# A change to a kernel

A Trainium2 kernel in raw Bass. Each change is traced through the code before it is run; then its result is given, and at the end why.

## The inputs

From the reference program:

~~~python
kernel_name = 'mk_adj_ffn_d1_adj_r2_54eb05'
~~~

The reference program's inputs, by name, type and shape:

~~~text
x: float32 [1354, 256]
adj: float32 [1354, 1354]
L0_gnn_Wq: float32 [256, 2048]
L0_gnn_Wk: float32 [256, 2048]
L0_gnn_Wv: float32 [256, 2048]
L0_gnn_Wout: float32 [2048, 256]
L0_ffn_Wg: float32 [256, 8]
L0_ffn_bg: float32 [8]
L0_ffn_W1: float32 [8, 256, 1024]
L0_ffn_b1: float32 [8, 1024]
L0_ffn_W2: float32 [8, 1024, 256]
L0_ffn_b2: float32 [8, 256]
~~~

## The kernel

This version passes the check below. Parts that the changes do not touch are left out, as marked.

~~~python
from contextlib import ExitStack
import concourse.bass as bass
from concourse import mybir
ALU = mybir.AluOpType
ACT = mybir.ActivationFunctionType
AX = mybir.AxisListType
F32 = mybir.dt.float32
F16 = mybir.dt.float16
I32 = mybir.dt.int32
U32 = mybir.dt.uint32
P = 128
N = 1354
D = 256
H = 8
E = 8
FF = 1024
DT = D // P
FT = FF // P
T = (N + P - 1) // P
# ... lines 20 to 24 left out
BLOCKS = (2 * N + E * (P - 1)) // P
# ... lines 26 to 35 left out
XR, YR = 4, 4
QUADS = (BLOCKS - 1) // 4
GROUPS = 15
EPS = 1e-5
# ... lines 40 to 42 left out
S_V = 2.0 ** 8
# ... lines 44 to 47 left out
S_ACC = S_V
# ... lines 49 to 52 left out
assert BLOCKS == 4 * QUADS + 1 and PG[2][1] == 4
MASKED = -1.0e6
FLOOR = 1.5 * 2.0 ** 30
EARLY = 6
BATCHES = ((0, 3), (3, EARLY), (EARLY, 8), (8, T - 1), (T - 1, T))
# ... lines 58 to 65 left out
def build(nc, x, xp, adj, Wq, Wk, Wv, Wout, Wg, bg, W1, b1, W2, b2, out, w_split, yn_rows):
    with ExitStack() as ctx:
# ... lines 68 to 140 left out
        w1_or_yn = f.take(2 * 2048 + XR * 2 * D, F16)
        w1_lo = w1_or_yn[:, 0:2 * 2048].rearrange("p (j f n) -> p j f n", j=2, f=DT)
        last_hT = w1_lo[:, 1, :, :].rearrange("p f n -> p (f n)").rearrange("p (s f n) -> p s f n", s=2, f=FT)
        xb = w1_or_yn[:, 2 * 2048:].rearrange("p (j n) -> p j n", j=XR)
# ... lines 145 to 154 left out
        we = f.take(E * 8192, F16).rearrange("p (e n) -> p e n", e=E)
        w1_s = [we[:, :, 2048 * s:2048 * (s + 1)].rearrange("p e (f n) -> p e f n", f=DT) for s in range(2)]
        w2_s = [we[:, :, 4096 + 2048 * s:4096 + 2048 * (s + 1)].rearrange("p e (f n) -> p e f n", f=FT)
# ... lines 158 to 162 left out
        xT = f.take(2 * 2 * D, F16).rearrange("p (r s f n) -> p r s f n", r=2, s=2, f=DT)
        block_hot = f.take(2 * T * BLOCKS, F16).rearrange("p (k t j) -> p k t j", k=2, t=T)
        block_id = f.take(2 * T * BLOCKS, F16).rearrange("p (k t j) -> p k t j", k=2, t=T)
# ... lines 166 to 176 left out
        jb_i = f.take(BLOCKS + 1, I32)
        jb_f = f.take(BLOCKS + 1, F16)
# ... lines 179 to 201 left out
        block_gate = f.take(2 * 2 * T * BLOCKS, F16).rearrange("p (s k t j) -> p s k t j", s=2, k=2, t=T)
        spare = f.take(BLOCKS, F32)
        token = f.take(BLOCKS, U32)
        slot_gate = f.take(BLOCKS, F32)
        jcmp = f.take((BLOCKS + 1) * E, F32).rearrange("p (j e) -> p j e", e=E)
        jexp = f.take(BLOCKS + 1, F32)
# ... lines 208 to 219 left out
        GLOG = ((0, 3, 7), (3, EARLY, 4), (EARLY, T - 1, 7), (T - 1, T, 4))
# ... lines 221 to 224 left out
        token_ps, gate_ps = ps[:, 4, 0:BLOCKS], ps[:, 5, 0:BLOCKS]
        names = """jexp_step base_step place_step rows_step gate_step ends_step newton2_step newton_step consts_ready x_tail_zero xp_loaded x_loaded b1_loaded xmean_set half_set xvar_done guess_done rstd_done
# ... lines 227 to 232 left out
            yn_early yn_late yn_out ynsp_hi ynsp_lo ynT_done ynT_ready gate_in wg_hi wg_lo gates_done glog_ready top8_ready idx_ready idxf_ready gap_ready expgap_ready
# ... lines 234 to 238 left out
            base_scale_ready base_bias_ready base_ready base_stored b2_loaded experts_ready ex_T ex_x ex_w ex_h gelu_done ex_h_hi ex_h_lo ex_o
# ... lines 240 to 243 left out
        x_in = [sem(f"x_in{r}") for r in range(XR)]
        x_turned = [sem(f"x_turned{r}") for r in range(2)]
        expert_loaded = [sem(f"expert_loaded{e}") for e in range(E)]
# ... lines 247 to 291 left out
        def _(sp):
# ... lines 293 to 358 left out
                    sp.dma_start(acc[:, 0:T - 1, :], xp[0:(T - 1) * P, :].rearrange("(t p) d -> p t d", p=P)).then_inc(s["xp_loaded"], 16)
                    sp.wait_ge(s["x_tail_zero"], 1)
                    sp.dma_start(acc[0:TAIL, T - 1, :], xp[(T - 1) * P:N, :]).then_inc(s["xp_loaded"], 16)
                    sp.wait_ge(s["w_lo"], ROOM)
                sp.dma_start(bias[:, a:b, :], adj[a * P:b * P, :].rearrange("(t p) n -> p t n", p=P)).then_inc(adj_in[k], 16)
            sp.wait_ge(s["tail_zero"], 1)
            sp.dma_start(bias[0:TAIL, T - 1, :], adj[(T - 1) * P:N, :]).then_inc(adj_in[3], 16)
            sp.wait_ge(s["prob_pad"], 1)
            piece = 0
            for h in range(H - 1):
                for t in range(T):
                    turn(h, t)
                    if t == 7:
                        rows_turn(h + 1)
                    if t == 8 and h < H - 2:
                        rows_in(h + 2)
                    if t == 5 and h > 0:
                        expert_piece(piece)
                        piece += 1
                wout(h + 1)
                for _ in range(min(4, 4 * E - piece)):
                    expert_piece(piece)
                    piece += 1
            assert piece == 4 * E
            def expert_in(e):
                sp.dma_start(we[:, e, :].rearrange("p (k n) -> p k n", k=4), w_split[e * P:(e + 1) * P, :, :]).then_inc(expert_loaded[e], 16)
            def experts_in(es):
                for e in es:
                    sp.wait_ge(expert_loaded[e], 16)
                    sp.sem_inc(s["experts_ready"], 1)
            h = H - 1
            def row_turn(t):
                sp.wait_ge(s["ynsp_lo"], t + 1)
                sp.dma_start_transpose(ynT[:, t, :, :, :].rearrange("p s f n -> p (s f) n"),
                                       ynsp[:, t, :, :].rearrange("p s d -> p (s d)")).then_inc(y_turned[t // 3], 16)
            sp.wait_ge(s["proj_done"], GROUPS * h + 12)
            for t in range(T):
                turn(h, t)
                if t == 0:
                    sp.wait_ge(s["logits_done"], T * h + 1)
                    expert_in(0)
                if t == 2:
                    sp.wait_ge(s["piece_stored"], 16 * 4 * E)
                    sp.dma_start(wg_sb, Wg.rearrange("(f p) e -> p f e", p=P)).then_inc(s["gate_in"], 16)
                    sp.dma_start(bgbc, bg.partition_broadcast(P)).then_inc(s["gate_in"], 16)
                    sp.dma_start(b2bc, b2.partition_broadcast(P)).then_inc(s["b2_loaded"], 16)
                if t == 6:
                    row_turn(0)
                if t == 7:
                    row_turn(1)
                    row_turn(2)
# ... lines 410 to 442 stand in the diff
            gp = nc.gpsimd
            gp.memset(ident[:], 0.0).then_inc(s["consts_ready"], 1)
            pool.wait_ge(s["consts_ready"], 1)
            gp.affine_select(out=ident[:], in_=ident[:], compare_op=ALU.not_equal, fill=1.0, base=0,
                             pattern=[[-1, P]], channel_multiplier=1).then_inc(s["consts_ready"], 1)
            pool.wait_ge(s["consts_ready"], 2)
            gp.tensor_scalar(ident16[:], ident[:], 1.0, None, ALU.mult).then_inc(s["consts_ready"], 1)
            gp.memset(wscale[:], S_W).then_inc(s["consts_ready"], 1)
            gp.memset(zero[:], 0.0).then_inc(s["consts_ready"], 1)
            def rows_guess(h):
                pool.wait_ge(s["xvar_done"], h + 1)
                gp.tensor_tensor(xrstd[:], xvar[:], minus_half[:, 0:2], ALU.pow).then_inc(s["guess_done"], 1)
            gp.memset(minus_half[:], -0.5).then_inc(s["half_set"], 1)
            pool.wait_ge(s["half_set"], 1)
            gp.memset(prow[:, 1, N + REST:NP], 0.0).then_inc(s["prob_pad"], 1)
            gp.memset(qT[:, :, :, N:QW], 0.0).then_inc(s["pads_ready"], 1)
            gp.memset(vT[:, :, :, N:QW], 0.0).then_inc(s["pads_ready"], 1)
            rows_guess(0)
            pool.wait_ge(s["w_lo"], ROOM)
            gp.memset(bias[:, T - 1, :], 0.0).then_inc(s["tail_zero"], 1)
            rows_guess(1)
            pool.wait_ge(s["masks_ready"], T)
            pool.wait_ge(s["consts_ready"], 5)
            gp.memset(pool_credit[:], 0.0).then_inc(s["stage_free"], 2)
            def split_piece(n):
                e, q = n // 4, n % 4
                src = stage[:, q % 2, :]
                pool.wait_ge(s[f"piece_loaded{q % 2}"], 16 * (n // 2) + 16)
                gp.tensor_tensor(src, src, wscale[:].to_broadcast([P, 1024]), ALU.mult).then_inc(s["piece_scaled"], 1)
                pool.wait_ge(s["piece_scaled"], n + 1)
                gp.tensor_tensor(split_out[:, 0, :], src, zero[:].to_broadcast([P, 1024]), ALU.add).then_inc(s["piece_hi"], 1)
                pool.wait_ge(s["piece_hi"], n + 1)
                gp.tensor_tensor(split_out[:, 1, :], src, split_out[:, 0, :], ALU.subtract).then_inc(s["stage_free"], 1)
                pool.wait_ge(s["stage_free"], n + 3)
                a, c = 2 * (q // 2), (q % 2) * 1024
                gp.dma_start(w_split[e * P:(e + 1) * P, a:a + 2, c:c + 1024], split_out).then_inc(s["piece_stored"], 16)
                pool.wait_ge(s["piece_stored"], 16 * n + 16)
            piece = 0
            for h in range(H - 1):
                if h > 0:
                    rows_guess(h + 1)
                    split_piece(piece)
                    piece += 1
                for _ in range(min(4, 4 * E - piece)):
                    split_piece(piece)
                    piece += 1
            assert piece == 4 * E
            pool.wait_ge(s["piece_stored"], 16 * 4 * E)
            gp.iota(iota_i, pattern=[[1, P]], base=0, channel_multiplier=0).then_inc(s["route_ints"], 1)
            gp.iota(jb_i, pattern=[[P, BLOCKS + 1]], base=0, channel_multiplier=0).then_inc(s["route_ints"], 1)
            gp.iota(ids_i[:, 0:T], pattern=[[P, T]], base=1, channel_multiplier=1).then_inc(s["route_ints"], 1)
# ... lines 494 to 510 left out
            for n, (a, b) in enumerate(((0, 3), (3, EARLY))):
# ... lines 512 to 514 left out
            for t in range(T):
                pool.wait_ge(s["ynsp_lo"], t + 1)
                rows = ynsp[:, t, :, :].rearrange("p s d -> p (s d)")
                gp.dma_start(yn_rows[t * P:(t + 1) * P, :], rows).then_inc(s["yn_out"], 16)
                if t == 0:
                    gp.dma_start(yn_rows[NP:N + P, :], rows[0:N + P - NP, :]).then_inc(s["yn_out"], 16)
            def gather(j):
                gp.indirect_dma_start(xb[:, j % XR, :], None, yn_rows[:, :],
                                      bass.IndirectOffsetOnAxis(ap=token[:, j:j + 1], axis=0)).then_inc(x_in[j % XR], 16)
            pool.wait_ge(s["spare_ready"], 2)
            pool.wait_ge(s["yn_out"], 16 * (T + 1))
            for j in range(XR):
                gather(j)
            for j in range(BLOCKS):
                if j + XR < BLOCKS:
                    if j < 2:
                        pool.wait_ge(s["ex_T"], j + 1)
                    else:
                        pool.wait_ge(x_turned[j % 2], 16 * (j // 2))
                    pool.wait_ge(x_in[j % XR], 16 * (j // XR + 1))
                    gather(j + XR)
# ... lines 536 to 543 left out
        def _(act):
            A = nc.scalar
            def copy(dst, src, scale):
                return A.activation(dst, src, ACT.Copy, scale=scale)
# ... lines 548 to 561 left out
            def probs(h, t):
# ... lines 563 to 566 left out
                A.activation(prob[:, 0:N], logits, ACT.Exp, bias=shift[:], scale=1.0 / HALF,
                             accum_out=col(sums, t)).then_inc(s["exp_done"], 1)
            def probs_hi(h, t):
# ... lines 570 to 578 left out
                A.activation(prow[:, 0, 0:N], prob[:, 0:N], act_to, scale=scale)
                A.activation(prow[:, 0, N:NP], prob[:, NP - P:N - REST], act_to, scale=scale).then_inc(s["p_hi"], 1)
# ... lines 581 to 588 left out
            def row_scaled(t):
# ... lines 590 to 592 left out
                A.activation(yn[:, t % 2, :], acc[:, t, :], ACT.Identity, bias=col(rbias, t), scale=col(rstd, t)).then_inc(s["yn_early"], 1)
            def row_hi(t):
                act.wait_ge(s["rbias_ready"], batch_of(t))
                A.activation(ynsp[:, t, 0, :], acc[:, t, :], ACT.Identity, bias=col(rbias, t), scale=col(rstd, t)).then_inc(s["ynsp_hi"], 1)
            def row_base(t):
                act.wait_ge(s["base_scale_ready"], batch_of(t))
                act.wait_ge(s["base_bias_ready"], batch_of(t))
                if t < T - 1:
                    act.wait_ge(s["yn_early"], t + 1)
                else:
                    act.wait_ge(s["yn_late"], 1)
                act.wait_ge(s["ynsp_hi"], t + 1)
                A.activation(acc[:, t, :], acc[:, t, :], ACT.Identity, bias=col(base_bias, t), scale=col(base_scale, t)).then_inc(s["base_ready"], 1)
            def row_T_out(t):
                act.wait_ge(s["ynT_done"], t - EARLY + 1)
                if t >= 8:
                    act.wait_ge(s["gates_done"], t - 7)
                copy(ynT[:, t % 8, :, :, :].rearrange("p s f n -> p (s f n)"), ynT_ps[t - EARLY], 1.0).then_inc(s["ynT_ready"], 1)
            def root(n, a, b):
                act.wait_ge(s["var2_done"], n)
                A.activation(std[:, a:b], std[:, a:b], ACT.Sqrt, scale=1.0 / (S_X * S_X)).then_inc(s["std2_done"], 1)
            def head(h, first=False, last=False):
# ... lines 615 to 620 left out
                        weights_hi(range(k + 3, k + 5))
                act.wait_ge(s["wo_loaded"], 16 * h + 16)
                copy(wo_s[:, 0, :, :], wo_in, S_W).then_inc(s["wo_hi"], 1)
                for k in range(8, 12):
                    group(h, k)
                group(h, 12)
                probs(h, 0)
                for k in range(13, GROUPS):
                    group(h, k)
                probs_hi(h, 0)
                for t in range(1, T if last else T - 1):
                    probs(h, t)
                    probs_hi(h, t)
                    if first and t == 2:
                        act.wait_ge(s["xp_loaded"], 32)
                        copy(acc[:, :, :], acc[:, :, :], S_ACC).then_inc(s["acc_done"], 1)
                    if t == 6 and not last:
                        rows_hi(h + 1)
                    if last and t == 6:
                        act.wait_ge(s["gate_in"], 32)
                        copy(wg_s[:, 0, :, :], wg_sb, S_W).then_inc(s["wg_hi"], 1)
                    if last and t == 6:
                        for k in range(3):
                            row_scaled(k)
                            row_hi(k)
                    if last and t == 8:
                        for k in range(3):
                            row_base(k)
                    if last and t == 9:
                        for k in range(3, EARLY - 1):
                            row_scaled(k)
                            row_hi(k)
            act.wait_ge(s["consts_ready"], 5)
            A.activation(act_dummy[:, 0:1], zero[:], ACT.Exp)
            weights_hi(range(2))
            rows_hi(0)
            weights_hi(range(2, 4))
            head(0, first=True)
            for h in range(1, H - 1):
                head(h)
            head(H - 1, last=True)
            row_scaled(EARLY - 1)
            row_hi(EARLY - 1)
            A.activation(act_dummy[:, 1:2], zero[:], ACT.Sqrt)
            root(3, 6, 8)
            for t in range(6, 8):
                row_scaled(t)
                row_hi(t)
            for t in range(3, EARLY):
                row_base(t)
            root(4, 8, 10)
# ... lines 672 to 685 stand in the diff
            act.wait_ge(s["gap_ready"], 1)
            A.activation(expgap, gap, ACT.Exp).then_inc(s["expgap_ready"], 1)
            A.activation(act_dummy[:, 2:3], zero[:], ACT.Gelu)
            def gelu(j, e):
                for ft in range(FT):
                    if ft % 4 == 0:
                        act.wait_ge(s["ex_h"], 2 * j + ft // 4 + 1)
                        act.wait_ge(s["ex_h_lo"], 2 * j + ft // 4 + 1)
                    last = A.activation(hid[:, ft * P:(ft + 1) * P], flat[:, 512 * H_BANK + ft * P:512 * H_BANK + (ft + 1) * P],
# ... lines 695 to 702 stand in the diff
                for u in range(4):
# ... lines 704 to 709 stand in the diff
            def row_stats(tag, t):
                return V.bn_stats(stats[:, t, :], acc[:, t, :]).then_inc(s["stats%s_done" % tag], 1)
            def row_vars(tag, a, b, eps):
                dve.wait_ge(s["stats%s_done" % tag], b)
                for t in range(a, b):
                    V.bn_aggr(meanvar[:, t, :], stats[:, t, :]).then_inc(s["meanvar%s_done" % tag], 1)
                dve.wait_ge(s["meanvar%s_done" % tag], b)
                V.tensor_scalar(std[:, a:b], meanvar[:, a:b, 1], eps, None, ALU.add).then_inc(s["var%s_done" % tag], 1)
            def rows_var(h):
                dve.wait_ge(s["x_loaded"], 32 * (h + 1))
                for t, k in HROWS:
                    V.bn_stats(xstats[0:k, t, :], xh[0:k, t, :]).then_inc(s["rows_step"], 1)
                dve.wait_ge(s["rows_step"], 4 * h + 2)
                for t, k in HROWS:
                    V.bn_aggr(xmeanvar[0:k, t, :], xstats[0:k, t, :]).then_inc(s["rows_step"], 1)
                dve.wait_ge(s["rows_step"], 4 * h + 4)
                V.tensor_scalar(xvar[:], xmeanvar[:, :, 1], EPS, None, ALU.add).then_inc(s["xvar_done"], 1)
            def rows_scale(h):
                dve.wait_ge(s["xvar_done"], h + 1)
                dve.wait_ge(s["guess_done"], h + 1)
                V.tensor_tensor(xhalf[:], xrstd[:], xrstd[:], ALU.mult).then_inc(s["newton_step"], 1)
                dve.wait_ge(s["newton_step"], 3 * h + 1)
                V.tensor_tensor(xhalf[:], xhalf[:], xvar[:], ALU.mult).then_inc(s["newton_step"], 1)
                dve.wait_ge(s["newton_step"], 3 * h + 2)
                V.tensor_scalar(xhalf[:], xhalf[:], -0.5, 1.5, ALU.mult, ALU.add).then_inc(s["newton_step"], 1)
                dve.wait_ge(s["newton_step"], 3 * h + 3)
                V.tensor_tensor(xrstd[:], xrstd[:], xhalf[:], ALU.mult).then_inc(s["rstd_done"], 1)
            def rows_normal(h):
                dve.wait_ge(s["rstd_done"], h + 1)
                for t, k in HROWS:
                    V.tensor_scalar(xh[0:k, t, :], xh[0:k, t, :], xmeanvar[0:k, t, 0:1], xrstd[0:k, t:t + 1], ALU.subtract, ALU.mult
                                    ).then_inc(s["xn_ready"], 1)
            def rows_lo(h):
                dve.wait_ge(s["xT_hi"], h + 1)
                if h > 0:
                    for t, k in XS_ROWS:
                        last = V.scalar_tensor_tensor(xsp[0:k, t, 1, :], xh[0:k, t, :], S_X, xsp[0:k, t, 0, :], ALU.mult, ALU.subtract)
                    last.then_inc(s["xs_lo"], 1)
                    return
                V.scalar_tensor_tensor(xnT[:, 1, :, 0:HR], xT_ps, S_X, xnT[:, 0, :, 0:HR], ALU.mult, ALU.subtract).then_inc(s["xT_lo"], 1)
            V.memset(xh[32:64, 1, :], 0.0).then_inc(s["xmean_set"], 1)
            V.memset(accT[:], 0.0).then_inc(s["xmean_set"], 1)
            V.memset(xmeanvar[:], 1.0).then_inc(s["xmean_set"], 1)
            V.memset(acc[:, T - 1, :], 0.0).then_inc(s["x_tail_zero"], 1)
            dve.wait_ge(s["xmean_set"], 3)
            rows_var(0)
            rows_scale(0)
            rows_normal(0)
            def weights_lo(chunks):
                for c in chunks:
                    dve.wait_ge(s["w_hi"], c + 1)
# ... lines 761 to 800 left out
            def gather_rows(h, t):
                i = h * T + t
                V.reciprocal(recip[:], col(sums, t)).then_inc(s["recip_ready"], 1)
                n = h * (T - 2) + t + 1
                dve.wait_ge(s["recip_ready"], n)
                V.tensor_scalar(norm[:], col(rowmax, t), 0.5 * HALF * MASKED, recip[:], ALU.is_gt, ALU.mult).then_inc(s["norm_ready"], 1)
                dve.wait_ge(s["norm_ready"], n)
                dve.wait_ge(s["av_done"], i + 1)
                if i == 0:
                    dve.wait_ge(s["acc_done"], 1)
                V.scalar_tensor_tensor(acc[:, t, :], ps[:, (LAST_O_BANK[t] if h == H - 1 else O_BANK[t % 2]), 0:D], norm[:], acc[:, t, :], ALU.mult, ALU.add).then_inc(s["acc_done"], 1)
            def mask_part(t):
                dve.wait_ge(adj_in[[a <= t < b for a, b in ADJ].index(True)], 16)
                if t == 0:
                    dve.wait_ge(s["w_lo"], 12)
                if t >= 2:
                    dve.wait_ge(s["masks_ready"], t - 1)
                V.tensor_scalar(masked[t % 2], bias[:, t, :], 0.0, S_LOGIT * MASKED, ALU.is_equal, ALU.mult).then_inc(s["masks_made"], 1)
                dve.wait_ge(s["masks_made"], t + 1)
                V.scalar_tensor_tensor(bias[:, t, :], bias[:, t, :], S_LOGIT / HALF, masked[t % 2], ALU.mult, ALU.add).then_inc(s["masks_ready"], 1)
# ... lines 821 to 836 left out
            def ln_base(n, a, b):
                V.tensor_scalar(base_scale[:, a:b], rstd[:, a:b], 1.0 / S_X, 1.0 / S_ACC, ALU.mult, ALU.add).then_inc(s["base_scale_ready"], 1)
# ... lines 839 to 865 left out
                dve.wait_ge(s["idxf_ready"], n)
                for k in range(2):
                    V.tensor_tensor(one[:, k, a:b, :], iota_f[:, 0:E].unsqueeze(1).to_broadcast([P, b - a, E]),
                                    idxf[:, a:b, k:k + 1].to_broadcast([P, b - a, E]), ALU.is_equal).then_inc(s["onehot_ready"], 1)
                dve.wait_ge(s["onehot_ready"], 2 * n)
                V.tensor_tensor(chosen[:, a:b, :], one[:, 0, a:b, :], one[:, 1, a:b, :], ALU.add).then_inc(s["chosen_ready"], 1)
            def place(n, a, b, ranks):
                dve.wait_ge(s["rank_done"], n)
                V.tensor_tensor(pick[:, :, a:b, :], one[:, :, a:b, :], ranks.unsqueeze(1).to_broadcast([P, 2, b - a, E]), ALU.mult).then_inc(s["place_step"], 1)
                dve.wait_ge(s["place_step"], 2 * n - 1)
                V.tensor_reduce(rankp[:, :, a:b], pick[:, :, a:b, :], AX.X, ALU.add).then_inc(s["place_step"], 1)
                dve.wait_ge(s["place_step"], 2 * n)
                V.tensor_scalar(floor[:, :, a:b], rankp[:, :, a:b], 0.5 - P // 2, FLOOR, ALU.add, ALU.add).then_inc(s["floor_ready"], 1)
                dve.wait_ge(s["floor_ready"], n)
                V.tensor_scalar(block_e[:, :, a:b], floor[:, :, a:b], FLOOR, None, ALU.subtract).then_inc(s["block_e_ready"], 1)
                V.scalar_tensor_tensor(neg_row[:, :, a:b], floor[:, :, a:b], FLOOR, rankp[:, :, a:b], ALU.subtract, ALU.subtract).then_inc(s["neg_row_ready"], 1)
            def rows_hot(n, k, a, b):
                dve.wait_ge(s["neg_row_ready"], n)
                for t in range(a, b):
                    V.tensor_scalar(row_hot[:, k, t, :], iota_n, neg_row[:, k, t:t + 1], None, ALU.is_equal).then_inc(s["row_hot_ready"], 1)
            def group(h, k):
                dve.wait_ge(s["proj_hi"], GROUPS * h + k + 1)
                hi, src, scale = group_io(k, 0)
                lo, _, _ = group_io(k, 1)
                if k == GROUPS - 1:
                    V.scalar_tensor_tensor(vo_low, src[:, 3, :], scale, hi[:, 3, :], ALU.mult, ALU.subtract)
                    hi, lo, src = hi[:, 0:3, :], lo[:, 0:3, :], src[:, 0:3, :]
                V.scalar_tensor_tensor(lo, src, scale, hi, ALU.mult, ALU.subtract).then_inc(s["proj_lo"], 1)
            def stats2(t):
                dve.wait_ge(s["acc_done"], T * (H - 1) + t + 2)
                row_stats("2", t)
            def head(h, first=False, last=False):
                group(h, 0)
                group(h, 1)
                if not first:
                    gather_rows(h - 1, T - 3)
                else:
                    weights_lo(range(4, 6))
                group(h, 2)
                group(h, 3)
                if not first:
                    probs_lo(h - 1, T - 1)
                else:
                    weights_lo(range(6, 8))
                    dve.wait_ge(s["b1_done"], 1)
                    V.tensor_copy(b1T[:], ps[:, 6, 0:E * FT]).then_inc(s["b1_ready"], 1)
                group(h, 4)
                group(h, 5)
                if first:
                    weights_lo(range(8, 10))
                group(h, 6)
# ... lines 917 to 945 stand in the diff
                        row_lo(3 * (t // 3) - 6)
                        row_lo(3 * (t // 3) - 5)
                    if t == 3 and not last:
                        rows_var(h + 1)
                    if t == 5 and not last:
                        rows_scale(h + 1)
                        rows_normal(h + 1)
                    if t >= LAG:
                        gather_rows(h, t - LAG)
                        if last:
                            stats2(t - LAG)
                    if not last and t >= T - 2:
                        pair_scale(h, t)
                    if last and t == 6:
                        fold_pair()
                    if last and t in (6, 9):
                        n = t // 3 - 1
                        ln_newton(n, 3 * n - 3, 3 * n)
                        ln_bias(n, 3 * n - 3, 3 * n)
                        ln_base(n, 3 * n - 3, 3 * n)
                    if last and t == 7:
                        row_lo(2)
                    if t == 7 and not last:
                        rows_lo(h + 1)
                    if last and t == 8:
                        dve.wait_ge(s["wg_hi"], 1)
                        V.scalar_tensor_tensor(wg_s[:, 1, :, :], wg_sb, S_W, wg_s[:, 0, :, :], ALU.mult, ALU.subtract).then_inc(s["wg_lo"], 1)
                if last:
                    row_vars("2", 6, 8, EPS * S_ACC * S_ACC)
                    gather_rows(h, T - 3)
                    stats2(T - 3)
                    probs_lo(h, T - 1)
                    row_lo(EARLY - 1)
                    ln_root(3, 6, 8)
                    ln_bias(3, 6, 8)
                    top_two(0)
                    row_lo(6)
                    row_lo(7)
                    gather_rows(h, T - 2)
                    stats2(T - 2)
                    row_vars("2", 8, 10, EPS * S_ACC * S_ACC)
# ... lines 987 to 998 stand in the diff
                    top_two(1)
                    row_lo(T - 1)
                    top_two(2)
                    choose(1, 0, T - 1)
                    ln_base(5, T - 1, T)
                    top_two(3)
                    choose(2, T - 1, T)
            V.memset(dve_credit[:, 0:1], 0.0).then_inc(s["wo_free"], 1)
            weights_lo(range(2))
            rows_lo(0)
            weights_lo(range(2, 4))
            head(0, first=True)
            for h in range(1, H - 1):
                head(h)
            head(H - 1, last=True)
            place(1, 0, T - 1, rank)
            place(2, T - 1, T, rank_last[:, 0:1, :])
            V.tensor_scalar(padc, rank_last[:, 1, :], P // 2 - 0.5, FLOOR, ALU.add, ALU.add).then_inc(s["ends_step"], 1)
            dve.wait_ge(s["ends_step"], 1)
            V.tensor_scalar(padf, padc, FLOOR, None, ALU.subtract).then_inc(s["ends_step"], 1)
            dve.wait_ge(s["ends_step"], 2)
            V.tensor_tensor_scan(ends, onesr, padf, 0.0, ALU.mult, ALU.add).then_inc(s["ends_step"], 1)
            dve.wait_ge(s["ends_step"], 3)
            V.tensor_tensor(base, ends, padf, ALU.subtract).then_inc(s["ends_step"], 1)
            dve.wait_ge(s["ends_step"], 4)
            dve.wait_ge(s["place_step"], 4)
            V.tensor_tensor(pick, one, base.unsqueeze(1).unsqueeze(1).to_broadcast([P, 2, T, E]), ALU.mult).then_inc(s["base_step"], 1)
            dve.wait_ge(s["base_step"], 1)
            V.tensor_reduce(basep, pick, AX.X, ALU.add).then_inc(s["base_step"], 1)
            dve.wait_ge(s["base_step"], 2)
            dve.wait_ge(s["block_e_ready"], 2)
            V.tensor_tensor(blockf, basep, block_e, ALU.add).then_inc(s["blockf_ready"], 1)
            dve.wait_ge(s["blockf_ready"], 1)
            for k in range(2):
                V.tensor_tensor(block_hot[:, k, :, :], jb_f[:, 0:BLOCKS].unsqueeze(1).to_broadcast([P, T, BLOCKS]),
                                blockf[:, k, :].unsqueeze(2).to_broadcast([P, T, BLOCKS]), ALU.is_equal).then_inc(s["block_hot_ready"], 1)
                dve.wait_ge(s["block_hot_ready"], k + 1)
                V.tensor_tensor(block_id[:, k, :, :], block_hot[:, k, :, :], ids[:, 0:T].unsqueeze(2).to_broadcast([P, T, BLOCKS]),
                                ALU.mult).then_inc(s["block_id_ready"], 1)
            for k in range(2):
                rows_hot(2, k, 0, T)
            V.tensor_tensor(gap, top8[:, :, 1], top8[:, :, 0], ALU.subtract).then_inc(s["gap_ready"], 1)
            dve.wait_ge(s["token_done"], 1)
            V.scalar_tensor_tensor(spare, token_ps, 0.0, ids[:, T:T + 1].to_broadcast([P, BLOCKS]), ALU.is_equal, ALU.mult
                                   ).then_inc(s["spare_ready"], 1)
            dve.wait_ge(s["spare_ready"], 1)
            V.scalar_tensor_tensor(token, token_ps, -1.0, spare, ALU.add, ALU.add).then_inc(s["spare_ready"], 1)
            V.tensor_tensor(jcmp[0:1, :, :], jb_f[0:1, :].unsqueeze(2).to_broadcast([1, BLOCKS + 1, E]),
                            ends[0:1, :].unsqueeze(1).to_broadcast([1, BLOCKS + 1, E]), ALU.is_ge).then_inc(s["jexp_step"], 1)
            dve.wait_ge(s["jexp_step"], 1)
# ... lines 1049 to 1052 left out
            word = jexp[0:1, 5:BLOCKS + 1:4]
# ... lines 1054 to 1073 left out
            def x_parts(j):
                dve.wait_ge(s["ex_T"], j + 1)
                V.tensor_copy(xT[:, j, :, :, :].rearrange("p s f n -> p (s f n)"), xt_bank).then_inc(s["ex_x"], 1)
            def w1_low(j, place, e):
                dve.wait_ge(s["experts_ready"], e + 1)
# ... lines 1079 to 1096 left out
            def quad(i, first=False, last=False):
                nonlocal ahead
                e = ahead
                for u in range(4):
# ... lines 1101 to 1103 left out
                    if not (last and u == 3):
                        dve.wait_ge(s["ex_h"], 2 * j)
# ... lines 1106 to 1117 left out
            dve.wait_ge(s["yn_out"], 16 * (T + 1))
            w1_low(0, 0, e[0])
            x_parts(0)
            for a in range(2):
                for k in range(2):
                    V.tensor_tensor(block_gate[:, a, k, :, :], block_hot[:, k, :, :],
                                    gate_s[:, a, k, :].unsqueeze(2).to_broadcast([P, T, BLOCKS]), ALU.mult).then_inc(s["block_gate_ready"], 1)
# ... lines 1125 to 1136 left out
        def _(pe):
# ... lines 1138 to 1226 left out
            def gates(t):
                if t < EARLY:
                    pe.wait_ge(y_turned[t // 3], 48)
                else:
                    pe.wait_ge(s["ynT_ready"], t - EARLY + 1)
# ... lines 1232 to 1242 left out
            def row_T(t):
                pe.wait_ge(s["ynsp_lo"], t + 1)
                if t == T - 1:
                    pe.wait_ge(s["ynT_ready"], 1)
                else:
                    pe.wait_ge(s["logits_done"], T * H)
                for q in range(2 * DT):
                    last = M.transpose(ynT_ps[t - EARLY][:, q * P:(q + 1) * P], ynsp[:, t, q // DT, (q % DT) * P:(q % DT + 1) * P], ident16[:])
                last.then_inc(s["ynT_done"], 1)
# ... lines 1252 to 1261 left out
                last.then_inc(s["av_hi_done"], 2)
                pe.wait_ge(s["turned_lo"], 16 * (i + 2))
                for half in range(2):
                    for c in range(T):
                        k, part = (P, 0) if c < T - 1 else (TAIL + REST, 1)
                        last = M.matmul(outs[half], vo[0:k, part, c, half * P:(half + 1) * P], pairT[0:k, 1 - place, c, 0:PAIRED],
                                        start=False, stop=c == T - 1)
                last.then_inc(s["av_done"], 2)
            def pair_turned():
                pe.wait_ge(s["logits_done"], T * (H - 1) + 7)
                for half in range(2):
                    cols = accT[:, half, :]
                    M.transpose(fold_ps[:, half * P:(half + 1) * P], cols[:, 0:P], ident[:])
                    last = M.transpose(fold_ps[0:TAIL, D + half * P:D + (half + 1) * P], cols[:, P:PAIRED], ident[:])
                last.then_inc(s["fold_done"], 1)
            def head(h, first=False):
                if not first:
                    project(h, 0)
                    project(h, 1)
                    attend(h - 1, T - 3)
                project(h, 2, first)
                project(h, 3, first)
                if first:
                    pe.wait_ge(s["b1_loaded"], 16)
                    M.transpose(ps[:, 6, 0:E * FT], b1rows, ident[0:E * FT, 0:E * FT]).then_inc(s["b1_done"], 1)
                project(h, 4, first)
                project(h, 5, first)
                for k in range(6, 9):
                    project(h, k, first)
                if not first:
                    attend_pair(h - 1)
                for k in range(9, 12):
                    project(h, k, first)
                scores(h, 0)
                for k in range(12, 15):
                    project_out(h, k)
                for t in range(1, T):
                    scores(h, t)
                    if t >= LAG:
                        attend(h, t - LAG)
                    if h == H - 1 and t == 6:
                        pair_turned()
            project(0, 0, True)
            pe.wait_ge(s["pads_ready"], 2)
            project(0, 1, True)
            head(0, first=True)
            for h in range(1, H):
                head(h)
            attend(H - 1, T - 3)
            pe.wait_ge(s["wg_lo"], 1)
            for t in range(3):
# ... lines 1313 to 1324 stand in the diff
            gates(10)
            pe.wait_ge(s["route_consts"], 9)
            pe.wait_ge(s["chosen_ready"], 1)
            pe.wait_ge(s["acc_done"], T * H)
            M.matmul(rank, ones, chosen[:, T:T + 1, :].to_broadcast([P, T - 1, E]), start=True, stop=False)
            for t in range(T - 2):
                M.matmul(rank[:, t + 1:T - 1, :], ones, chosen[:, t:t + 1, :].to_broadcast([P, T - 2 - t, E]),
                         start=False, stop=False, skip_group_check=True)
            M.matmul(rank, tri, chosen[:, 0:T - 1, :], start=False, stop=True).then_inc(s["rank_done"], 1)
            pe.wait_ge(s["ynT_ready"], 4)
            for t in range(T - 1):
                M.matmul(rank_last, ones, chosen[:, t:t + 1, :].to_broadcast([P, 2, E]), start=t == 0, stop=False)
            pe.wait_ge(s["chosen_ready"], 2)
            M.matmul(rank_last[:, 0:1, :], tri, chosen[:, T - 1:T, :], start=False, stop=False, skip_group_check=True)
            M.matmul(rank_last[:, 1:2, :], ones[0:TAIL, :], chosen[0:TAIL, T - 1:T, :], start=False, stop=False, skip_group_check=True)
            M.matmul(rank_last, ones, chosen[:, T:T + 1, :].to_broadcast([P, 2, E]), start=False, stop=True).then_inc(s["rank_done"], 1)
            for k in range(2):
                pe.wait_ge(s["block_id_ready"], k + 1)
                for t in range(T):
                    pe.wait_ge(s["row_hot_ready"], T * k + t + 1)
                    last = M.matmul(token_ps, row_hot[:, k, t, :], block_id[:, k, t, :], start=k == 0 and t == 0, stop=k == 1 and t == T - 1)
            last.then_inc(s["token_done"], 1)
            def block_T(j):
                pe.wait_ge(x_in[j], 16)
                if j > 0:
                    pe.wait_ge(s["ex_x"], j)
                for q in range(2 * DT):
                    last = M.transpose(xt_bank[:, q * P:(q + 1) * P], xb[:, j, q * P:(q + 1) * P], ident16[:])
                last.then_inc(s["ex_T"], 1)
            def w1_part(e, place, a, k, ft):
                if a == 1:
                    return w1_lo[:, place, k, ft * P:(ft + 1) * P]
                return w1_s[a][:, bass.ds(e, 1), k, ft * P:(ft + 1) * P].rearrange("p e n -> p (e n)")
            def block_H(j, e, place, first=False):
                pe.wait_ge(s["experts_ready"], e + 1)
                if j < 2:
                    pe.wait_ge(s["ex_x"], j + 1)
                else:
                    pe.wait_ge(x_turned[j % 2], 16 * (j // 2))
                pe.wait_ge(s["ex_w"], j + 1)
                for half in range(2):
                    if not first:
                        pe.wait_ge(s["gelu_done"], 2 * j - 1 + half)
                    for ft in range(4 * half, 4 * half + 4):
                        for k in range(DT):
                            last = three(flat[:, 512 * H_BANK + ft * P:512 * H_BANK + (ft + 1) * P],
                                         lambda a: w1_part(e, place, a, k, ft),
                                         lambda b: xT[:, j % 2, b, k, :], k == 0, k == DT - 1)
                    last.then_inc(s["ex_h"], 1)
            def block_O(j, e, first=False, last=False):
                if not first and not last:
# ... lines 1376 to 1439 left out
~~~

## The check

Each version is built for the chip and then run in the instruction-level simulator with its race detector on. The run must end, and the outputs must be finite and agree with the reference within bounds. A version can fail by a data race, a semaphore race, a deadlock, NaN or inf, wrong values, a read of memory that it has not written, or a refusal by the build. The simulator fills memory that was never written with NaN and refuses most reads of bytes that still belong to an earlier tile.

## Change 1, to the kernel above

~~~diff
--- before.py
+++ after.py
@@ -410,33 +410,24 @@
             for k in range(3, EARLY):
                 row_turn(k)
             sp.wait_ge(s["logits_done"], T * H)
-            for e in range(1, 5):
+            for e in range(1, 3):
                 expert_in(e)
+            sp.wait_ge(s["yn_out"], 16 * (T + 1))
+            expert_in(3)
             experts_in(range(3))
             sp.wait_ge(s["base_ready"], T)
             for rows, view in token_rows(out, acc[:, :, :]):
                 sp.dma_start(rows, view).then_inc(s["base_stored"], 16)
-            def x_turn(j):
-                sp.wait_ge(x_in[j % XR], 16 * (j // XR + 1))
-                sp.wait_ge(s["ex_h"], 2 * (j - 1))
-                sp.dma_start_transpose(xT[:, j % 2, :, :, :].rearrange("p s f n -> p (s f) n"), xb[:, j % XR, :]).then_inc(x_turned[j % 2], 16)
             for j in range(2):
                 sp.wait_ge(x_in[j], 16)
+            expert_in(4)
             sp.wait_ge(s["av_done"], T * H)
-            expert_in(5)
-            experts_in((3,))
-            x_turn(2)
-            expert_in(6)
-            experts_in((4,))
-            x_turn(3)
-            expert_in(7)
-            experts_in((5,))
-            x_turn(4)
-            experts_in((6,))
-            x_turn(5)
-            experts_in((7,))
-            for j in range(6, BLOCKS):
-                x_turn(j)
+            experts_in((3, 4))
+            for e in range(5, E):
+                for k in range(4):
+                    sp.dma_start(we[:, e, 2048 * k:2048 * (k + 1)], w_split[e * P:(e + 1) * P, k, :]).then_inc(expert_loaded[e], 16)
+                    sp.wait_ge(expert_loaded[e], 16 * (k + 1))
+                sp.sem_inc(s["experts_ready"], 1)
             sp.wait_ge(s["mixed"], 16 * BLOCKS)
         @block.gpsimd
         def _(pool):
@@ -672,14 +663,13 @@
             for t in range(8, 10):
                 row_scaled(t)
                 row_hi(t)
-            row_base(6)
+            root(5, 10, 11)
             row_T_out(6)
             row_T_out(7)
-            root(5, 10, 11)
-            row_T_out(8)
             row_hi(10)
-            row_T_out(9)
-            row_T_out(10)
+            for t in range(8, T):
+                row_T_out(t)
+            row_base(6)
             for t in range(7, T):
                 row_base(t)
             A.activation(act_dummy[:, 1:2], zero[:], ACT.Exp)
@@ -695,8 +685,13 @@
                                         ACT.Gelu, bias=b1T[:, bass.ds(e * FT + ft, 1)], scale=1.0 / (S_X * S_W))
                     if ft % 4 == 3:
                         last.then_inc(s["gelu_done"], 1)
+            def x_turn(j):
+                act.wait_ge(x_in[j % XR], 16 * (j // XR + 1))
+                act.wait_ge(s["ex_h"], 2 * (j - 1))
+                A.dma_start_transpose(xT[:, j % 2, :, :, :].rearrange("p s f n -> p (s f) n"), xb[:, j % XR, :]).then_inc(x_turned[j % 2], 16)
             act.wait_ge(s["block_expert_ready"], 1)
             gelu(0, experts_of(A, 0)[0])
+            x_turn(2)
             ahead = experts_of(A, 0)
             for i in range(QUADS):
                 e = ahead
@@ -704,6 +699,8 @@
                     if u == 2 and i < QUADS - 1:
                         ahead = experts_of(A, i + 1)
                     gelu(4 * i + u + 1, e[u + 1])
+                    if 4 * i + u + 3 < BLOCKS:
+                        x_turn(4 * i + u + 3)
         @block.vector
         def _(dve):
             V = nc.vector
@@ -917,29 +914,28 @@
                 group(h, 7)
                 if first:
                     weights_lo(range(10, 12))
-                    mask_part(0)
                 dve.wait_ge(s["wo_hi"], h + 1)
                 V.scalar_tensor_tensor(wo_s[:, 1, :, :], wo_in, S_W, wo_s[:, 0, :, :], ALU.mult, ALU.subtract).then_inc(s["wo_free"], 1)
                 if not first:
                     gather_pair(h - 1)
                 for k in range(8, 12):
                     group(h, k)
-                    if first and k == 9:
-                        mask_part(1)
+                if first:
+                    mask_part(0)
                 row_logits(h, 0)
                 row_shift(h, 0)
                 for k in range(12, GROUPS):
                     group(h, k)
                 if first:
-                    mask_part(2)
+                    mask_part(1)
                 probs_lo(h, 0)
                 for t in range(1, T):
                     row_logits(h, t)
                     row_shift(h, t)
                     if t >= 2:
                         probs_lo(h, t - 1)
-                    if first and t + 2 < T:
-                        mask_part(t + 2)
+                    if first and t + 1 < T:
+                        mask_part(t + 1)
                     if last and t in (6, 9):
                         row_vars("2", t - 6, t - 3, EPS * S_ACC * S_ACC)
                     if last and t in (7, 10):
@@ -987,12 +983,12 @@
                     ln_base(3, 6, 8)
                     ln_root(4, 8, 10)
                     ln_bias(4, 8, 10)
+                    gather_rows(h, T - 1)
+                    stats2(T - 1)
+                    row_vars("2", T - 1, T, EPS * S_ACC * S_ACC)
                     row_lo(8)
                     row_lo(9)
                     ln_base(4, 8, 10)
-                    gather_rows(h, T - 1)
-                    stats2(T - 1)
-                    row_vars("2", T - 1, T, EPS * S_ACC * S_ACC)
                     ln_root(5, T - 1, T)
                     ln_bias(5, T - 1, T)
                     row_scaled(T - 1)
@@ -1313,12 +1309,10 @@
                 gates(t)
             attend(H - 1, T - 2)
             attend(H - 1, T - 1)
-            row_T(6)
-            row_T(7)
+            for t in range(EARLY, T - 1):
+                row_T(t)
             for t in range(3, EARLY):
                 gates(t)
-            row_T(8)
-            row_T(9)
             for t in range(EARLY, T - 1):
                 gates(t)
             row_T(10)
~~~

### Trace

1. Inventory.
 - SP hunk: `expert_in` for experts 1-7 is re-timed, with a new wait on `yn_out`. `x_turn` leaves SP. Experts 5-7 load in four pieces each, touching `we`, `w_split`, `expert_loaded`, `experts_ready`.
 - ACT hunk 1: `root(5)`, `row_T_out`, `row_hi(10)` and `row_base(6)` are reordered (`ynT_ps`, `ynT`, `std`, `acc`).
 - ACT hunks 2 and 3: `x_turn` is issued from ACT between the `gelu` calls (`xT`, `xb`, `x_turned`, `ex_h`).
 - DVE hunk 1: `mask_part` runs later (`bias`, `masked`, `masks_made`, `masks_ready`).
 - DVE hunk 2: `gather_rows(T-1)`, `stats2`, `row_vars` move ahead of `row_lo(8)`.
 - PE hunk: `row_T(6..9)` runs before `gates(3..5)`.

2. Constants. T = 11 and TAIL = 74. BLOCKS = (2708 + 1016)//128 = 29, QUADS = 7, XR = 4.

3. SP loads. Do the experts enter `we` earlier than their old guards allowed? Experts 1 and 2 keep `logits_done`. Expert 3 gains `yn_out` 192, and expert 4 gains `base_ready` and `x_in`; both are later than before. Expert 5 still follows `base_ready`, `x_in[0..1]` and `av_done`. Experts 6 and 7 lose the waits inside `x_turn(2)` and `x_turn(3)`, namely `ex_h` 2 and 4. `xT`, `block_hot`, `block_gate`, `token` and `w1_or_yn` are taken from the same `f` as `we`, so the printed takes point to disjoint bytes. Older attention and routing buffers are covered by `x_in[0]`: `gather(0)` follows `spare_ready` 2 and `yn_out` 192, and `token_done` follows every `gates` call on PE. The bases of `f` are left out. No printed user of `we[6]` or `we[7]` is left unordered.

4. Pieces. `we[:, e, 2048 * k:2048 * (k + 1)]` is [128, 2048] and `w_split[e * P:(e + 1) * P, k, :]` is the same shape. For k = 0..3 the waits are 16, 32, 48, 64, each before the next issue, so no increments mix. `experts_ready` runs 3, then 5, then 6, 7, 8, and the readers ask for `e + 1`. The order of experts is kept.

5. Can SP hang at `yn_out` 192? In their printed loop, Pool's twelve row stores wait for `ynsp_lo` 1..11. The SP transposes `row_turn(3..5)` are issued earlier. The experts are wanted only after tokens exist, and `base_ready` and `base_stored` come later still. No row producer printed waits on them, so SP passes.

6. ACT `x_turn`, first trips. `gelu(0)` has waited for `ex_h` 2. `x_turn(2)` waits for `x_in[2]` 16 and `ex_h` 2, then writes `xT[:, 0]`. Its readers, `block_H(0)`, have then finished. Next come `gelu(1)` and `x_turn(3)` with `ex_h` 4. Middle: i = 3, u = 1 gives `gelu(14)` and `x_turn(16)` with `ex_h` 30 and `x_in[0]` 80. Last: i = 6, u = 1 gives `gelu(26)` and `x_turn(28)`; u = 2 gives 29, which the guard rejects. Every j from 2 to 28 is issued once.

7. Does the ACT wait close a cycle with Pool? `gather(6)` waits for `x_turned[0]` 16, which is `x_turn(2)`. From j = 6 on, the latest turn that `gather(j)` needs is that of j-4, which ACT issues four steps before `x_turn(j)`. PE's `block_H(j)` waits for `x_turned[j%2]` at 16*(j//2), issued after `gelu(j-2)`, and `gelu(j-2)` needs only earlier blocks. Lines 536-543 are left out; block j-1's output would need nothing of ACT later than `gelu(j-1)`, which comes before `x_turn(j+1)`. No cycle. `x_turn(j+2)` is issued only after `block_H(j)` has passed its `x_turned` wait, so two turns never share a count in flight.

8. Two transposing streams. The Trainium skill's DMA page says crossbar transposes on SP and ACT must not be in flight together, and that the later stream must wait for the full completion count. The last SP transposes are `row_turn(3..5)`. PE waits for `y_turned[...]` 48 in `gates(0..5)`, then computes `rank`, which leads to `token_done`, `spare_ready`, the gathers and `x_in[2]`. `x_turn(2)` waits for that, so the streams are ordered. The transpose is 2-byte, into SBUF and from an HWDGE engine, hence legal.

9. Late DVE order. `gather_rows(T-1)` needs `av_done` 88 from `attend(H - 1, T - 1)`, which PE issues before any `row_T`. `stats2(T-1)` waits for `acc_done` 77 + 10 + 2 = 89, which is 88 gathers plus ACT's copy. `row_vars` makes `var2_done` 5. ACT's `root(5)` needs exactly that, and everything ahead of it on ACT (`row_hi(9)`) needs `rbias_ready` 4 from `ln_bias(4)`, placed before the moved block. `row_scaled(8)` and `row_scaled(9)` reuse `yn` halves of rows 6 and 7, whose `row_lo` is earlier on DVE. No cycle.

10. PE and ACT tail. `row_T(8)` and `row_T(9)` need `ynsp_lo` 9 and 10, from `row_lo(8)` and `row_lo(9)`, before `top_two(1)`, so the later `gates(3..5)` block nothing they need. `row_T_out(8)` needs `ynT_done` 3 and `gates_done` 1, which is `gates(0)`. `row_hi(10)` needs `rbias_ready` 5 from `ln_bias(5)`; `root(5)` has already run. `row_lo(10)` follows `top_two(1)`, then `row_T(10)` after `gates(6..9)`, which need `row_T_out(6..9)`. Those precede `row_T_out(10)` on ACT. `row_base(6..10)` come last, and only SP's `base_ready` counts them in the printed lines. This closes.

11. PSUM of the moved `row_T(8)` and `row_T(9)`. Could they overwrite an O bank still being read? They wait for `ynsp_lo` 9, which now follows `gather_rows(T-1)` on DVE, so every O bank has been read. The definition of `ynT_ps` is left out. `row_T(8)` had no wait on `ynT_ready` before either, and the ACT copies keep their order among themselves. `GLOG` places gates 3-5 in bank 4; that they are written after the transposes adds no printed overlap.

12. Masks. Coverage: `mask_part(0)` before `row_logits(h, 0)`, `mask_part(1)` before t = 1, then t = 1..9 gives parts 2..10. All eleven are made, each before its logits. Pool's `masks_ready` T is still met, and nothing between the old and new place of a part waits on that part.

13. Is the last write of `bias[:, t, :]` visible to `row_logits(0, t)`? Formerly `mask_part(t+1)` waited for `masks_made` t+2, whose increment lies behind part t's second instruction, and so ordered the write. Now part t's `scalar_tensor_tensor` directly precedes the reader, and its own wait for `masks_made` t+1 lies before that write. The skill's VectorE page says a same-engine read after write is unsafe without a wait. For parts 0 to 3 safety therefore rests on a `masks_ready` t+1 wait in `row_logits`, which is left out. The printed code waits explicitly for same-engine results almost everywhere (`row_vars`, `rows_scale`, `place`), and `masks_ready` is incremented per part. This stays an unseen risk and not a shown fault.

14. `masked[t % 2]` reuse: part t waits for `masks_ready` t-1, so part t-2 has finished reading. Pool's later pieces wait for all eleven.

15. Weighing. No printed line yields a deadlock, a mixed semaphore or a wrong index. The riskiest new access is ACT's transpose into `xT[:, j % 2]`, closed by `act.wait_ge(s["ex_h"], 2 * (j - 1))` and by the `x_in` chain behind `y_turned`. The residual risks are the unseen wait in `row_logits` and the unseen bytes under experts 6 and 7, each of which would be a data race. A pass is the forecast.

Verdict before the run: it passes the check (chance of passing: 77 in 100).

### Result

The version passed the check. It also gave the right result on a Trainium2 chip.

## Why change 1 passed

A near version deadlocked:

~~~text
DeadlockException: Deadlock detected!
simulate(): machine quiescent with 5 timeline(s) still parked — deadlock:
  Core 0: SP is stuck at I-788 (EventSemaphore, just before kernel.py:425): expert_loaded4 (Sem247) is 0 and must be >= 16. Nothing found on this core adds to it.
  Core 0: DVE is stuck at I-24463 (FusedRegOps, just before kernel.py:1072): experts_ready (Sem211) is 4 and must be >= 5. SP I-788 (EventSemaphore, just before kernel.py:425) would add 1, but SP is stuck at it; 3 more instructions would add to it.
[cut]
~~~

From that version to this one:

~~~diff
--- before.py
+++ after.py
@@ -419,4 +419,7 @@
             for rows, view in token_rows(out, acc[:, :, :]):
                 sp.dma_start(rows, view).then_inc(s["base_stored"], 16)
+            for j in range(2):
+                sp.wait_ge(x_in[j], 16)
+            expert_in(4)
             sp.wait_ge(s["av_done"], T * H)
             experts_in((3, 4))
~~~

The easiest place to break is the rewritten SP load order. The code decides it: each `sp.wait_ge(expert_loaded[e], 16)` in `experts_in` needs an earlier `expert_in(e)`, the only printed incrementer for experts 0 to 4. The first loop now issues experts 1 and 2. `expert_in(3)` follows `yn_out` 192, and `expert_in(4)` follows the two `x_in` waits, before `experts_in((3, 4))`. Experts 5 to 7 load four pieces each, with waits at 16, 32, 48 and 64, then `sem_inc`. `experts_ready` thus reaches 8.

The near version differs only by lacking the `x_in` loop and `expert_in(4)`. Its message says `expert_loaded4` is 0, must be >= 16, and nothing adds to it. SP had counted experts 0 to 2 and then 3, so `experts_ready` stood at 4. DVE needed 5, and SP, the next to add, was stuck. The missing load explains this hang; what the `x_in` waits alone prevent was not run.

The transposes moved to ACT also hold. `act.wait_ge(s["ex_h"], 2 * (j - 1))` protects `xT[:, j % 2]` from `block_H(j - 2)`. The `x_in` chain puts ACT's first transpose after SP's last, as the Trainium skill requires of two transposing streams.

The trace in hindsight. The forecast was right. Steps 3 and 4 decided it, though neither paired every `experts_in` entry with its load, which is the point the near version breaks. Step 13 is false in "directly precedes the reader": `probs_lo(h, 0)` stands between part 1 and its `row_logits`, and `rows_var(h + 1)` between part 4 and its own. It is direct for part 0. Its sentence on the former order does not cover part 10, since no part 11 existed to follow it. Step 1 is false in saying that experts 1 and 2 are re-timed: they keep their place after `logits_done`, as step 3 says. Step 3 names only `ex_h` 2 and 4 as the lost waits, but `x_turn(2)` and `x_turn(3)` also waited for `x_in[2]` and `x_in[3]` at 16. Steps 3, 7, 11 and 13 leaned on left-out lines: the bases of `f`, Pool's lines 536-543, `ynT_ps`, and any wait in `row_logits`. The pass shows that no race was detected there in the simulator, and the chip result was right; neither shows what orders the mask write.

To carry over. When loads are split out of one loop and re-timed around waits on the same queue, list every index waited on and find its load earlier in that queue. Then check that the counter the consumers read reaches its last value.
